# A change to a kernel

A Trainium2 kernel in raw Bass. Each change is traced through the code before it is run; then its result is given, and at the end why.

## The inputs

From the reference program:

~~~python
kernel_name = 'mk_macaron_d1_jaxref_r8_10ed35'
~~~

The reference program's inputs, by name, type and shape:

~~~text
L0_attn_x: float32 [8, 512, 128]
L0_attn_ln_w: float32 [128]
L0_attn_ln_b: float32 [128]
L0_attn_tmk: float32 [128]
L0_attn_tmv: float32 [128]
L0_attn_tmr: float32 [128]
L0_attn_decay_w: float32 [128]
L0_attn_Wk: float32 [128, 128]
L0_attn_Wv: float32 [128, 128]
L0_attn_Wr: float32 [128, 128]
L0_attn_Wo: float32 [128, 128]
L0_ffn_wf: float32 [128, 128]
L0_ffn_uf: float32 [128, 128]
L0_ffn_bf: float32 [128]
L0_ffn_wi: float32 [128, 128]
L0_ffn_ui: float32 [128, 128]
L0_ffn_bi: float32 [128]
L0_ffn_wc: float32 [128, 128]
L0_ffn_uc: float32 [128, 128]
L0_ffn_bc: float32 [128]
L0_ffn_wo: float32 [128, 128]
L0_ffn_uo: float32 [128, 128]
L0_ffn_bo: float32 [128]
L0_ffn_in_c: float32 [128]
~~~

## The kernel

This version passes the check below. Lines that stand in the diff are not repeated here, as marked.

~~~python
from contextlib import ExitStack
import concourse.bass as bass
from concourse import mybir
F32 = mybir.dt.float32
F32R = mybir.dt.float32r
ALU = mybir.AluOpType
ACT = mybir.ActivationFunctionType
P = 128
T = 8
N = 512
NT = N // P
HALF = N // 2
EPS = 1e-5
WEIGHTS = ["wi", "wc", "wf", "wo", "ui", "uc", "uf", "uo", "Wk", "Wv", "Wr", "Wo"]
VECTORS = ["bi", "bc", "bf", "in_c", "decay_w", "ln_w", "ln_b", "tmk", "tmv", "tmr"]
GATES = 3
def macaron_kernel(nc, x, out, weights, vectors, bo):
    ctx = ExitStack()
    with ctx:
        def sb(name, shape, dt=F32):
            return ctx.enter_context(nc.sbuf_tensor(name, shape, dt))
        def sem(name):
# ... lines 23 to 35 stand in the diff
        ident = sb("ident", [P, P])
# ... lines 37 to 50 stand in the diff
        a = sb("a", [P, N])
        a_hi, a_lo = sb("a_hi", [P, 2, N + 2], F32R), sb("a_lo", [P, 2, N + 2], F32R)
        k_sb, kv, s_sb = sb("k_sb", [P, N]), sb("kv", [P, N]), sb("s_sb", [P, N])
# ... lines 54 to 60 stand in the diff
        S = {}
        def s(name):
            if name not in S:
                S[name] = sem(name)
            return S[name]
        V = {n: v_cols[:, i:i + 1] for i, n in enumerate(VECTORS)}
        gate_bias = [V["bi"], V["bc"], V["bf"]]
        gate_fn = [ACT.Sigmoid, ACT.Tanh, ACT.Sigmoid]
        def wait(eng, name, value):
            if isinstance(value, int) and value <= 0:
                return
            eng.wait_ge(s(name), value)
        def run_slots(eng, slot, first, loop_from, loop_to, last):
            for i in range(first, loop_from):
                slot(i, i % 2)
            if loop_to > loop_from:
                assert (loop_to - loop_from) % 2 == 0 and loop_from % 2 == 0
                if LOOPS:
                    with eng.Fori(loop_from, loop_to - 1, 2) as i:
                        slot(i, 0)
                        slot(i + 1, 1)
                else:
                    for i in range(loop_from, loop_to):
                        slot(i, i % 2)
            for i in range(loop_to, last):
                slot(i, i % 2)
# ... lines 87 to 130 stand in the diff
                wait(act, "sc0", t + 1)
                wait(act, "t0", t - 1)
                normalise(y_rows[:, par], X[:, t], 0, par, 1, 3, "y0")
            def hi0(t, par):
# ... lines 135 to 142 stand in the diff
            def slot0(t, par):
                for hf in range(2):
                    cols = slice(hf * HALF, (hf + 1) * HALF)
                    for g in range(GATES):
                        wait(act, f"gate1_mm{hf}", GATES * t + g + 1)
                        wait(act, f"ig1_{hf}" if g < 2 else f"fc1_{hf}", t)
                        sc_e.activation(gate[:, g, cols], ps_half[hf][g][:, :HALF], gate_fn[g],
                                        bias=gate_bias[g]).then_inc(s(f"gate1_{hf}"), 1)
# ... lines 151 to 205 stand in the diff
                    sc_e.activation(x_hi[:, qpar], ps_t[:], ACT.Copy).then_inc(s("x2_hi"), 1)
                if nxt:
                    z1(t + 1, qpar)
                    a1(t + 1, qpar)
                if before:
                    for g in range(GATES):
                        wait(act, "gate2_mm", GATES * tp + g + 1)
                        wait(act, "ig2" if g < 2 else "fc2", tp)
                        sc_e.activation(gate[:, g], ps_gate[g][:], gate_fn[g],
                                        bias=gate_bias[g]).then_inc(s("gate2"), 1)
                    wait(act, "xo2_mm", tp + 1)
                    sc_e.activation(flat(XO[:, tp]), ps_r[:], ACT.Copy).then_inc(s("xo2"), 1)
# ... lines 218 to 228 stand in the diff
            g_e.memset(ident[:], 0.0).then_inc(s("pool_init"), 1)
            g_e.memset(minus_half[:], -0.5).then_inc(s("pool_init"), 1)
            g_e.memset(ones_row[:], 1.0).then_inc(s("ones_ready"), 1)
            pool.wait_ge(s("pool_init"), 2)
            g_e.affine_select(out=ident[:], in_=ident[:], compare_op=ALU.not_equal, fill=1.0,
                              base=0, pattern=[[-1, P]], channel_multiplier=1).then_inc(s("ident_ready"), 1)
            def chain(ops, own, t, done_at):
                for n, op in enumerate(ops):
                    i = op()
                    if n + 1 in done_at:
                        i.then_inc(s(done_at[n + 1]), 1)
                        if n + 1 < len(ops):
                            wait(pool, done_at[n + 1], t + 1)
                    else:
                        i.then_inc(s(own), 1)
# ... lines 244 to 274 stand in the diff
                wait(pool, "mv0", t + 1)
# ... lines 276 to 282 stand in the diff
                    wait(pool, f"c1_{hf}", t)
                    g_e.tensor_tensor(ig[:, cols], gate[:, 0, cols], gate[:, 1, cols],
# ... lines 285 to 320 stand in the diff
            def stats(src, ln, t, par, own, done, used):
                wait(dve, used, t - 1)
                for n in range(NT):
                    i = v_e.bn_stats(bn[:, ln, par, n], src[:, n])
                i.then_inc(s(own), 1)
                wait(dve, own, t + 1)
                for n in range(NT):
                    i = v_e.bn_aggr(mv[:, ln, par, n], bn[:, ln, par, n])
                i.then_inc(s(done), 1)
            def stats0(t, par):
                if isinstance(t, int) and t >= T:
                    return
                stats(X[:, t], 0, t, par, "bn0", "mv0", "sc0")
            def lo0(t, par):
# ... lines 335 to 358 stand in the diff
            dve.wait_ge(s("x_loaded"), 16 * (T - 2))
            stats0(2, 0)
            def slot0(t, par):
                for hf in range(2):
                    cols = slice(hf * HALF, (hf + 1) * HALF)
                    wait(dve, f"gate1_{hf}", GATES * (t + 1))
                    v_e.tensor_tensor(fc[:, cols], gate[:, 2, cols], c[:, cols], ALU.mult).then_inc(s(f"fc1_{hf}"), 1)
                    wait(dve, f"fc1_{hf}", t + 1)
                    wait(dve, f"ig1_{hf}", t + 1)
                    v_e.tensor_tensor(c[:, cols], fc[:, cols], ig[:, cols], ALU.add).then_inc(s(f"c1_{hf}"), 1)
                    wait(dve, f"c1_{hf}", t + 1)
                    v_e.tensor_copy(c_hi[:, cols], c[:, cols]).then_inc(s(f"c1_hi{hf}"), 1)
                    wait(dve, f"c1_hi{hf}", t + 1)
                    v_e.tensor_tensor(c_lo[:, cols], c[:, cols], c_hi[:, cols].bitcast(F32),
                                      ALU.subtract).then_inc(s(f"c1_lo{hf}"), 1)
                    if hf == 0:
# ... lines 375 to 393 stand in the diff
            def split_a(t, par):
                wait(dve, "a", t + 1)
                wait(dve, "r_mm", t - 1)
# ... lines 397 to 411 stand in the diff
                    v_e.tensor_tensor(kv[:], ps_v[:], k_sb[:], ALU.mult).then_inc(s("kv"), 1)
                    wait(dve, "kv", t + 1)
                    wait(dve, "o_mm", t)
                    v_e.tensor_tensor_scan(s_sb[:], decay[:, 0:1].to_broadcast([P, N]), kv[:], 0.0,
                                           ALU.mult, ALU.add).then_inc(s("scan"), 1)
                    wait(dve, "o_mm", t + 1)
                    wait(dve, "r", t + 1)
                    wait(dve, "t3", t)
                    v_e.tensor_tensor(ro[:], ps_o[:], r_sb[:], ALU.mult).then_inc(s("ro"), 1)
                if before:
                    wait(dve, "x2_hi", tp + 1)
                    v_e.tensor_tensor(x_lo[:, qpar], ps_t[:], x_hi[:, qpar].bitcast(F32), ALU.subtract).then_inc(s("x2_lo"), 1)
                if now:
                    wait(dve, "t3", t + 1)
                    wait(dve, "res1", t + 1)
                    v_e.tensor_tensor(flat(X[:, t]), ps_o[:], flat(res[:, par]), ALU.add).then_inc(s("x2"), 1)
                if nxt:
                    split_a(t + 1, qpar)
                if now:
                    wait(dve, "x2", t + 1)
                    stats(X[:, t], 2, t, par, "bn2", "mv2", "sc2")
                if before:
                    wait(dve, "gate2", GATES * (tp + 1))
                    v_e.tensor_tensor(fc[:], gate[:, 2], c[:], ALU.mult).then_inc(s("fc2"), 1)
                    wait(dve, "fc2", tp + 1)
                    wait(dve, "ig2", tp + 1)
                    v_e.tensor_tensor(c[:], fc[:], ig[:], ALU.add).then_inc(s("c2"), 1)
                    wait(dve, "c2", tp + 1)
# ... lines 440 to 462 stand in the diff
            def product3(dst, w_hi, w_lo, r_hi, r_lo, start, stop):
                t_e.matmul(dst, w_hi, r_hi, start=start, stop=False)
                t_e.matmul(dst, w_lo, r_hi, start=False, stop=False)
                return t_e.matmul(dst, w_hi, r_lo, start=False, stop=stop)
            def transpose4(dst, src):
# ... lines 468 to 493 stand in the diff
                    rows = slice(n * P, (n + 1) * P)
                    product3(dst[:, rows], c_hi[:, rows], c_lo[:, rows], wc_hi[:, 3], wc_lo[:, 3], True, False)
                    i = t_e.matmul(dst[:, rows], ones_row[:], bo_row[:], start=False, stop=True)
                i.then_inc(s(done), 1)
            t0(0, 0)
            pe.wait_ge(s("wx_ready"), 1)
            pe.wait_ge(s("wc_ready"), 1)
            pe.wait_ge(s("c_init"), 3)
            pe.wait_ge(s("ones_ready"), 1)
            def slot0(t, par):
                wait(pe, "x0_lo", t + 1)
                for hf in range(2):
                    cols = slice(hf * HALF, (hf + 1) * HALF)
                    wait(pe, f"c1_lo{hf}", t)
# ... lines 508 to 528 stand in the diff
                transpose4(ps_t, z_rows[:, par]).then_inc(s("t1"), 1)
            def mixed(dst, j, par, done):
                row, prev = slice(2, N + 2), slice(1, N + 1)
                product3(dst, mix_hi[:, 2 * j], mix_lo[:, 2 * j], a_hi[:, par, row], a_lo[:, par, row], True, False)
                product3(dst, mix_hi[:, 2 * j + 1], mix_lo[:, 2 * j + 1], a_hi[:, par, prev], a_lo[:, par, prev],
                         False, True).then_inc(s(done), 1)
# ... lines 535 to 542 stand in the diff
                now = not (isinstance(t, int) and t >= T)
                nxt = not (isinstance(t, int) and t + 1 >= T)
                before = not (isinstance(t, int) and t < 1)
                if now:
                    wait(pe, "a_lo", t + 1)
                    wait(pe, "k", t)
                    mixed(ps_k[:], 0, par, "k_mm")
                    wait(pe, "kv", t)
                    mixed(ps_v[:], 1, par, "v_mm")
                    wait(pe, "xo2", t - 1)
# ... lines 553 to 559 stand in the diff
                    transpose4(ps_t, y_rows[:, qpar]).then_inc(s("t2"), 1)
                    wait(pe, "c2_lo", tp)
                    for g in range(GATES):
                        wait(pe, "gate2", GATES * (tp - 1) + g + 1 if not isinstance(t, int) or tp else 0)
                        product3(ps_gate[g][:], wc_hi[:, g], wc_lo[:, g], c_hi[:], c_lo[:], True, False)
                if now:
                    wait(pe, "ro", t + 1)
                    transpose4(ps_o, ro.rearrange("p (n d) -> p n d", n=NT)).then_inc(s("t3"), 1)
                if nxt:
                    t1(t + 1, qpar)
                if before:
                    wait(pe, "x2_lo", tp + 1)
                    for g in range(GATES):
                        product3(ps_gate[g][:], wx_hi[:, g], wx_lo[:, g], x_hi[:, qpar], x_lo[:, qpar], False, True)\
                            .then_inc(s("gate2_mm"), 1)
                    wait(pe, "r", t + 1 if not isinstance(t, int) else min(t + 1, T))
                    project_rows(ps_r, qpar, "xo2_mm")
            run_slots(pe, slot1, 0, 2, 6, T + 1)
            pe.wait_ge(s("c2_lo"), T)
            final_c(bank[1], "cuo2_mm")
LOOPS = False
_WEIGHTS = {"wi": "L0_ffn_wi", "wc": "L0_ffn_wc", "wf": "L0_ffn_wf", "wo": "L0_ffn_wo",
            "ui": "L0_ffn_ui", "uc": "L0_ffn_uc", "uf": "L0_ffn_uf", "uo": "L0_ffn_uo",
            "Wk": "L0_attn_Wk", "Wv": "L0_attn_Wv", "Wr": "L0_attn_Wr", "Wo": "L0_attn_Wo"}
_VECTORS = {"bi": "L0_ffn_bi", "bc": "L0_ffn_bc", "bf": "L0_ffn_bf", "in_c": "L0_ffn_in_c",
            "decay_w": "L0_attn_decay_w", "ln_w": "L0_attn_ln_w", "ln_b": "L0_attn_ln_b",
            "tmk": "L0_attn_tmk", "tmv": "L0_attn_tmv", "tmr": "L0_attn_tmr"}
def kernel(**inputs):
    import numpy as np
    import concourse.bacc as bacc
# ... lines 590 to 601 stand in the diff
~~~

## The check

Each version is built for the chip and then run in the instruction-level simulator with its race detector on. The run must end, and the outputs must be finite and agree with the reference within bounds. A version can fail by a data race, a semaphore race, a deadlock, NaN or inf, wrong values, a read of memory that it has not written, or a refusal by the build. The simulator fills memory that was never written with NaN and refuses most reads of bytes that still belong to an earlier tile.

## Change 1, to the kernel above

~~~diff
--- before.py
+++ after.py
@@ -23,13 +23,12 @@
             return ctx.enter_context(nc.semaphore(name))
         X = sb("X", [P, T, NT, P])
         XO = sb("XO", [P, T, NT, P])
-        w_raw = sb("w_raw", [P, len(WEIGHTS), P])
+        w_t = sb("w_t", [P, len(WEIGHTS), P])
         wx_hi, wx_lo = sb("wx_hi", [P, 4, P], F32R), sb("wx_lo", [P, 4, P], F32R)
         wc_hi, wc_lo = sb("wc_hi", [P, 4, P], F32R), sb("wc_lo", [P, 4, P], F32R)
         mix = sb("mix", [P, 6, P])
         mix_hi, mix_lo = sb("mix_hi", [P, 6, P], F32R), sb("mix_lo", [P, 6, P], F32R)
-        wo_attn = sb("wo_attn", [P, P])
-        v_rows, v_cols = sb("v_rows", [len(VECTORS), P]), sb("v_cols", [P, len(VECTORS)])
+        v_cols = sb("v_cols", [P, len(VECTORS)])
         bo_row, ones_row = sb("bo_row", [1, P]), sb("ones_row", [1, P])
         tm_cols = sb("tm_cols", [P, 6])
         decay = sb("decay", [P, 1])
@@ -37,14 +36,13 @@
         minus_half = sb("minus_half", [P, NT])
         bn = sb("bn", [P, 3, 2, NT, 6])
         mv = sb("mv", [P, 3, 2, NT, 2])
-        sc = sb("sc", [P, 3, 2, 12, NT])
+        sc = sb("sc", [P, 3, 2, 8, NT])
         y_rows = sb("y_rows", [P, 2, NT, P])
-        x_hi, x_lo = sb("x_hi", [P, 2, N], F32R), sb("x_lo", [P, 2, N], F32R)
+        x_hi, x_lo = sb("x_hi", [P, T, N], F32R), sb("x_lo", [P, T, N], F32R)
         gate = sb("gate", [P, GATES, N])
         ig, fc, c = sb("ig", [P, N]), sb("fc", [P, N]), sb("c", [P, N])
         c_hi, c_lo = sb("c_hi", [P, N], F32R), sb("c_lo", [P, N], F32R)
         cuo = sb("cuo", [P, NT, P])
-        h = sb("h", [P, 2, NT, P])
         x1 = sb("x1", [P, 2, NT, P])
         z_rows = sb("z_rows", [P, 2, NT, P])
         res = sb("res", [P, 2, NT, P])
@@ -54,7 +52,7 @@
         r_sb, ro = sb("r_sb", [P, N]), sb("ro", [P, N])
         bank = [ctx.enter_context(nc.psum_tensor(f"bank{i}", [P, N], F32)) for i in range(8)]
         ps_t = bank[0]
-        ps_xo = bank[1]
+        ps_xo = bank[1:3]
         ps_half = [bank[2:5], bank[5:8]]
         ps_k, ps_v, ps_r, ps_o = bank[1], bank[2], bank[3], bank[4]
         ps_gate = bank[5:8]
@@ -87,44 +85,37 @@
         def flat(tile):
             return tile.rearrange("p n d -> p (n d)")
         block = ctx.enter_context(nc.Block())
-        def load_weight(eng, name):
-            i = WEIGHTS.index(name)
-            eng.dma_start(w_raw[:, i, :], weights[name]).then_inc(s(f"w_loaded{i // 4}"), 16)
+        def load_weights(eng, group):
+            eng.dma_start(w_t[:, 4 * group:4 * group + 4], weights[:, 4 * group:4 * group + 4]).then_inc(s(f"w{group}_loaded"), 16)
         @block.sync
         def _(sp):
-            xr = x.rearrange("t (n p) d -> t p n d", p=P)
-            orr = out.rearrange("t (n p) d -> t p n d", p=P)
-            sp.dma_start(X[:, 0], xr[0]).then_inc(s("x0_loaded"), 16)
-            for name in WEIGHTS[0:4]:
-                load_weight(sp, name)
-            sp.dma_start(X[:, 1], xr[1]).then_inc(s("x1_loaded"), 16)
+            sp.dma_start(X[:, 0], x[0]).then_inc(s("x0_loaded"), 16)
+            load_weights(sp, 0)
+            sp.dma_start(X[:, 1], x[1]).then_inc(s("x1_loaded"), 16)
             for t in range(2, T):
-                sp.dma_start(X[:, t], xr[t]).then_inc(s("x_loaded"), 16)
-            for name in WEIGHTS[8:12]:
-                load_weight(sp, name)
+                sp.dma_start(X[:, t], x[t]).then_inc(s("x_loaded"), 16)
+            load_weights(sp, 2)
             def store(t, _):
                 wait(sp, "out_ready", t + 1)
-                sp.dma_start(orr[t], X[:, t]).then_inc(s("stored"), 16)
+                sp.dma_start(out[t], X[:, t]).then_inc(s("stored"), 16)
             for t in range(T):
                 store(t, 0)
             sp.wait_ge(s("stored"), 16 * T)
         @block.scalar
         def _(act):
             sc_e = nc.scalar
-            for i, name in enumerate(VECTORS):
-                act.dma_start(v_rows[i:i + 1, :], vectors[name].rearrange("(a n) -> a n", a=1)).then_inc(s("v_loaded"), 16)
-            act.dma_start(bo_row[:], bo.rearrange("(a n) -> a n", a=1)).then_inc(s("v_loaded"), 16)
-            for name in WEIGHTS[4:8]:
-                load_weight(act, name)
+            act.dma_start(v_cols[:], vectors).then_inc(s("v_loaded"), 16)
+            load_weights(act, 1)
+            act.dma_start(bo_row[:], bo.rearrange("(a n) -> a n", a=1)).then_inc(s("bo_loaded"), 16)
             def normalise(dst, src, ln, par, scale_at, bias_at, done):
                 for n in range(NT):
                     i = sc_e.activation(dst[:, n], src[:, n], ACT.Identity,
                                         scale=sc[:, ln, par, scale_at, n:n + 1], bias=sc[:, ln, par, bias_at, n:n + 1])
                 i.then_inc(s(done), 1)
-            act.wait_ge(s("wx_t"), 1)
-            sc_e.activation(flat(wx_hi[:]), bank[1][:], ACT.Copy).then_inc(s("wx_hi"), 1)
-            act.wait_ge(s("wc_t"), 1)
-            sc_e.activation(flat(wc_hi[:]), bank[2][:], ACT.Copy).then_inc(s("wc_hi"), 1)
+            act.wait_ge(s("v_loaded"), 16)
+            sc_e.activation(decay[:], V["decay_w"], ACT.Sigmoid).then_inc(s("decay_ready"), 1)
+            act.wait_ge(s("w1_loaded"), 16)
+            sc_e.activation(flat(wc_hi[:]), flat(w_t[:, 4:8]), ACT.Copy).then_inc(s("wc_hi"), 1)
             def y0(t, par):
                 if isinstance(t, int) and t >= T:
                     return
@@ -135,8 +126,7 @@
                 if isinstance(t, int) and t >= T:
                     return
                 wait(act, "t0", t + 1)
-                wait(act, "xo1_mm", t - 1)
-                sc_e.activation(x_hi[:, par], ps_t[:], ACT.Copy).then_inc(s("x0_hi"), 1)
+                sc_e.activation(x_hi[:, t], ps_t[:], ACT.Copy).then_inc(s("x0_hi"), 1)
             y0(0, 0)
             hi0(0, 0)
             y0(1, 1)
@@ -151,55 +141,55 @@
                     if hf == 0:
                         hi0(t + 1, 1 - par)
                 y0(t + 2, par)
+            run_slots(act, slot0, 0, 2, T - 2, T)
+            def xo1(t):
                 wait(act, "xo1_mm", t + 1)
-                sc_e.activation(flat(XO[:, t]), ps_xo[:], ACT.Copy).then_inc(s("xo1"), 1)
-            run_slots(act, slot0, 0, 2, T - 2, T)
-            wait(act, "cuo1_mm", 1)
-            sc_e.activation(flat(cuo[:]), bank[1][:], ACT.Copy).then_inc(s("cuo1"), 1)
-            act.wait_ge(s("tm_ready"), 1)
-            act.wait_ge(s("wa_t"), 1)
-            for j in range(3):
-                for prev in range(2):
-                    i = sc_e.activation(mix[:, 2 * j + prev], bank[2][:, j * P:(j + 1) * P], ACT.Copy,
-                                        scale=tm_cols[:, 2 * j + prev:2 * j + prev + 1])
-            i.then_inc(s("mix_ready"), 1)
-            sc_e.activation(wo_attn[:], bank[2][:, 3 * P:], ACT.Copy).then_inc(s("wo_ready"), 1)
-            sc_e.activation(decay[:], V["decay_w"], ACT.Sigmoid).then_inc(s("decay_ready"), 1)
-            def tanh1(t, par):
+                sc_e.activation(flat(XO[:, t]), ps_xo[t % 2][:], ACT.Copy).then_inc(s("xo1"), 1)
+            def tanh1(t):
                 wait(act, "hpre1", t + 1)
-                sc_e.activation(flat(h[:, par]), flat(h[:, par]), ACT.Tanh).then_inc(s("h1"), 1)
+                sc_e.activation(flat(XO[:, t]), flat(XO[:, t]), ACT.Tanh).then_inc(s("h1"), 1)
             def z1(t, par):
                 wait(act, "sc1", t + 1)
                 wait(act, "t1", t - 1)
-                normalise(z_rows[:, par], x1[:, par], 1, par, 7, 8, "z1")
-                wait(act, "sc1b", t + 1)
-                wait(act, "x2", t - 1)
-                normalise(res[:, par], x1[:, par], 1, par, 9, 10, "res1")
+                normalise(z_rows[:, par], x1[:, par], 1, par, 1, 3, "z1")
             def a1(t, par):
                 wait(act, "t1", t + 1)
                 wait(act, "a_lo", t)
                 sc_e.activation(a[:], ps_t[:], ACT.Identity, scale=V["ln_w"], bias=V["ln_b"]).then_inc(s("a"), 1)
-            tanh1(0, 0)
+            xo1(0)
+            wait(act, "cuo1_mm", 1)
+            sc_e.activation(flat(cuo[:]), bank[3][:], ACT.Copy).then_inc(s("cuo1"), 1)
+            xo1(1)
+            tanh1(0)
+            xo1(2)
+            xo1(3)
+            tanh1(1)
+            xo1(4)
+            xo1(5)
             z1(0, 0)
+            xo1(6)
             a1(0, 0)
+            xo1(7)
             def slot1(t, par):
                 tp, qpar = t - 1, 1 - par
                 now = not (isinstance(t, int) and t >= T)
                 nxt = not (isinstance(t, int) and t + 1 >= T)
+                nxt2 = not (isinstance(t, int) and t + 2 >= T)
                 before = not (isinstance(t, int) and t < 1)
-                if nxt:
-                    tanh1(t + 1, qpar)
+                if now:
+                    wait(act, "k_mm", t + 1)
+                    wait(act, "kv", t)
+                    sc_e.activation(k_sb[:], ps_k[:], ACT.Copy).then_inc(s("k"), 1)
                 if before:
                     wait(act, "sc2", tp + 1)
                     wait(act, "t2", tp - 1)
                     normalise(y_rows[:, qpar], X[:, tp], 2, qpar, 1, 3, "y2")
                 if now:
-                    wait(act, "k_mm", t + 1)
-                    wait(act, "kv", t)
-                    sc_e.activation(k_sb[:], ps_k[:], ACT.Copy).then_inc(s("k"), 1)
                     wait(act, "r_mm", t + 1)
                     wait(act, "ro", t)
                     sc_e.activation(r_sb[:], ps_r[:], ACT.Sigmoid).then_inc(s("r"), 1)
+                if nxt2:
+                    tanh1(t + 2)
                 if before:
                     wait(act, "t2", tp + 1)
                     wait(act, "xo2_mm", tp - 1)
@@ -218,11 +208,9 @@
             run_slots(act, slot1, 0, 2, 6, T + 1)
             wait(act, "cuo2_mm", 1)
             sc_e.activation(flat(cuo[:]), bank[1][:], ACT.Copy).then_inc(s("cuo2"), 1)
-            def slot2(t, par):
-                wait(act, "hpre2_even" if par == 0 else "hpre2_odd", (t - par) // 2 + 1 if isinstance(t, int) else t)
-                sc_e.activation(flat(h[:, par]), flat(h[:, par]), ACT.Tanh).then_inc(s("h2"), 1)
             for t in range(T):
-                slot2(t, t % 2)
+                wait(act, f"hpre2_{t % 2}", t // 2 + 1)
+                sc_e.activation(flat(XO[:, t]), flat(XO[:, t]), ACT.Tanh).then_inc(s("h2"), 1)
         @block.gpsimd
         def _(pool):
             g_e = nc.gpsimd
@@ -244,31 +232,23 @@
                         wait(pool, own, (len(ops) - len(done_at)) * t + n + 1 - sum(d <= n for d in done_at))
             def scalars(ln, t, par, own, done, used):
                 mean, var = mv[:, ln, par, :, 0], mv[:, ln, par, :, 1]
-                q = [sc[:, ln, par, i] for i in range(12)]
+                q = [sc[:, ln, par, i] for i in range(8)]
                 wait(pool, used, t - 1)
-                chain([
-                    lambda: g_e.tensor_scalar(q[0], var, 1.0, EPS, ALU.mult, ALU.add),
+                by, plus = (1.0 + EPS, EPS * EPS) if ln == 1 else (1.0, EPS)
+                ops = [
+                    lambda: g_e.tensor_scalar(q[0], var, by, plus, ALU.mult, ALU.add),
                     lambda: g_e.tensor_tensor(q[1], q[0], minus_half[:], ALU.pow),
-                    lambda: g_e.tensor_tensor(q[2], mean, q[1], ALU.mult),
-                    lambda: g_e.tensor_scalar(q[3], q[2], -1.0, 0.0, ALU.mult, ALU.add),
-                ], own, t, {4: done})
-            def scalars1(t, par):
-                mean, var = mv[:, 1, par, :, 0], mv[:, 1, par, :, 1]
-                q = [sc[:, 1, par, i] for i in range(12)]
-                wait(pool, "res1", t - 1)
-                chain([
-                    lambda: g_e.tensor_scalar(q[0], var, 1.0, EPS, ALU.mult, ALU.add),
-                    lambda: g_e.tensor_tensor(q[1], q[0], minus_half[:], ALU.pow),
-                    lambda: g_e.tensor_tensor(q[2], var, q[1], ALU.mult),
+                    lambda: g_e.tensor_scalar(q[2], mean, -1.0, 0.0, ALU.mult, ALU.add),
                     lambda: g_e.tensor_tensor(q[3], q[2], q[1], ALU.mult),
-                    lambda: g_e.tensor_scalar(q[4], q[3], 1.0, EPS, ALU.mult, ALU.add),
-                    lambda: g_e.tensor_tensor(q[5], q[4], minus_half[:], ALU.pow),
-                    lambda: g_e.tensor_scalar(q[6], mean, -1.0, 0.0, ALU.mult, ALU.add),
-                    lambda: g_e.tensor_tensor(q[7], q[1], q[5], ALU.mult),
-                    lambda: g_e.tensor_tensor(q[8], q[6], q[7], ALU.mult),
-                    lambda: g_e.tensor_scalar(q[9], q[1], 1.0, 1.0, ALU.mult, ALU.add),
-                    lambda: g_e.tensor_tensor(q[10], q[6], q[1], ALU.mult),
-                ], "own1", t, {9: "sc1", 11: "sc1b"})
+                ]
+                if ln == 1:
+                    ops += [
+                        lambda: g_e.tensor_scalar(q[4], var, 1.0, EPS, ALU.mult, ALU.add),
+                        lambda: g_e.tensor_tensor(q[7], q[4], minus_half[:], ALU.pow),
+                        lambda: g_e.tensor_tensor(q[6], q[2], q[7], ALU.mult),
+                        lambda: g_e.tensor_scalar(q[5], q[7], 1.0, 1.0, ALU.mult, ALU.add),
+                    ]
+                chain(ops, own, t, {4: done, 8: "sc1b"} if ln == 1 else {4: done})
             def sc0(t, par):
                 if isinstance(t, int) and t >= T:
                     return
@@ -276,7 +256,24 @@
                 scalars(0, t, par, "own0", "sc0", "y0")
             for t in range(2):
                 sc0(t, t % 2)
+            def mix_part(t):
+                if t in (1, 2, 3):
+                    j = t - 1
+                    for prev in range(2):
+                        i = g_e.tensor_scalar(mix[:, 2 * j + prev], w_t[:, 8 + j], tm_cols[:, 2 * j + prev:2 * j + prev + 1],
+                                              0.0, ALU.mult, ALU.add)
+                    if j == 2:
+                        i.then_inc(s("mix_ready"), 1)
+                if t == 5:
+                    g_e.tensor_scalar(flat(mix_hi[:]), flat(mix[:]), 1.0, 0.0, ALU.mult, ALU.add).then_inc(s("mix_hi"), 1)
+                if t == 6:
+                    pool.wait_ge(s("mix_hi"), 1)
+                    g_e.tensor_tensor(flat(mix_lo[:]), flat(mix[:]), flat(mix_hi[:]).bitcast(F32), ALU.subtract).then_inc(s("mix_lo"), 1)
+            pool.wait_ge(s("w2_loaded"), 16)
+            pool.wait_ge(s("tm_ready"), 1)
             def slot0(t, par):
+                if t == 5:
+                    pool.wait_ge(s("mix_ready"), 1)
                 for hf in range(2):
                     cols = slice(hf * HALF, (hf + 1) * HALF)
                     wait(pool, f"gate1_{hf}", GATES * t + 2)
@@ -285,36 +282,54 @@
                                       ALU.mult).then_inc(s(f"ig1_{hf}"), 1)
                     if hf == 0:
                         sc0(t + 2, par)
+                        mix_part(t)
             run_slots(pool, slot0, 0, 2, T - 2, T)
-            def hpre(t, par, done, h_read):
-                wait(pool, h_read, t - 1)
-                g_e.tensor_tensor(flat(h[:, par]), flat(XO[:, t]), flat(cuo[:]), ALU.add).then_inc(s(done), 1)
+            def hpre(t, done):
+                g_e.tensor_tensor(flat(XO[:, t]), flat(XO[:, t]), flat(cuo[:]), ALU.add).then_inc(s(done), 1)
+            def res1(t, par):
+                wait(pool, "sc1b", t + 1)
+                wait(pool, "x2", t - 1)
+                for n in range(NT):
+                    i = g_e.tensor_scalar(res[:, par, n], x1[:, par, n], sc[:, 1, par, 5, n:n + 1],
+                                          sc[:, 1, par, 6, n:n + 1], ALU.mult, ALU.add)
+                i.then_inc(s("res1"), 1)
             wait(pool, "cuo1", 1)
-            hpre(0, 0, "hpre1", "x1")
+            wait(pool, "xo1", 2)
+            hpre(1, "hpre1")
             wait(pool, "mv1", 1)
-            scalars1(0, 0)
-            hpre(1, 1, "hpre1", "x1")
+            scalars(1, 0, 0, "own1", "sc1", "res1")
+            res1(0, 0)
+            wait(pool, "xo1", 3)
+            hpre(2, "hpre1")
+            wait(pool, "mv1", 2)
+            scalars(1, 1, 1, "own1", "sc1", "res1")
             def slot1(t, par):
                 tp, qpar = t - 1, 1 - par
                 nxt = not (isinstance(t, int) and t + 1 >= T)
                 nxt2 = not (isinstance(t, int) and t + 2 >= T)
+                nxt3 = not (isinstance(t, int) and t + 3 >= T)
                 before = not (isinstance(t, int) and t < 1)
                 if before:
                     wait(pool, "mv2", tp + 1)
                     scalars(2, tp, qpar, "own2", "sc2", "y2")
                 if nxt:
-                    wait(pool, "mv1", t + 2)
-                    scalars1(t + 1, qpar)
+                    res1(t + 1, qpar)
+                if nxt3:
+                    if isinstance(t, int):
+                        wait(pool, "xo1", t + 4)
+                    hpre(t + 3, "hpre1")
                 if nxt2:
-                    hpre(t + 2, par, "hpre1", "x1")
+                    wait(pool, "mv1", t + 3)
+                    wait(pool, "z1", t + 1)
+                    scalars(1, t + 2, par, "own1", "sc1", "res1")
                 if before:
                     wait(pool, "gate2", GATES * tp + 2)
                     wait(pool, "c2", tp)
                     g_e.tensor_tensor(ig[:], gate[:, 0], gate[:, 1], ALU.mult).then_inc(s("ig2"), 1)
-            run_slots(pool, slot1, 0, 2, 6, T + 1)
+            run_slots(pool, slot1, 0, 2, 4, T + 1)
             wait(pool, "cuo2", 1)
             for t in range(0, T, 2):
-                hpre(t, 0, "hpre2_even", "out_ready")
+                hpre(t, "hpre2_0")
         @block.vector
         def _(dve):
             v_e = nc.vector
@@ -335,24 +350,28 @@
                 if isinstance(t, int) and t >= T:
                     return
                 wait(dve, "x0_hi", t + 1)
-                v_e.tensor_tensor(x_lo[:, par], ps_t[:], x_hi[:, par].bitcast(F32),
+                v_e.tensor_tensor(x_lo[:, t], ps_t[:], x_hi[:, t].bitcast(F32),
                                   ALU.subtract).then_inc(s("x0_lo"), 1)
             v_e.memset(a_hi[:, :, 0:2].bitcast(F32), 0.0)
             v_e.memset(a_lo[:, :, 0:2].bitcast(F32), 0.0).then_inc(s("pad_ready"), 1)
             dve.wait_ge(s("x0_loaded"), 16)
             stats0(0, 0)
-            dve.wait_ge(s("v_t"), 1)
-            v_e.tensor_copy(v_cols[:], bank[3][:, 0:len(VECTORS)]).then_inc(s("v_ready"), 1)
-            dve.wait_ge(s("v_ready"), 1)
+            dve.wait_ge(s("v_loaded"), 16)
             v_e.tensor_copy(c[:], V["in_c"].to_broadcast([P, N])).then_inc(s("c_init"), 1)
             dve.wait_ge(s("c_init"), 1)
             v_e.tensor_copy(c_hi[:], c[:]).then_inc(s("c_init"), 1)
             dve.wait_ge(s("c_init"), 2)
             v_e.tensor_tensor(c_lo[:], c[:], c_hi[:].bitcast(F32), ALU.subtract).then_inc(s("c_init"), 1)
+            dve.wait_ge(s("w0_loaded"), 16)
+            v_e.tensor_copy(flat(wx_hi[:]), flat(w_t[:, 0:4])).then_inc(s("wx_hi"), 1)
             dve.wait_ge(s("wx_hi"), 1)
-            v_e.tensor_tensor(flat(wx_lo[:]), bank[1][:], flat(wx_hi[:]).bitcast(F32), ALU.subtract).then_inc(s("wx_ready"), 1)
+            v_e.tensor_tensor(flat(wx_lo[:]), flat(w_t[:, 0:4]), flat(wx_hi[:]).bitcast(F32), ALU.subtract).then_inc(s("wx_ready"), 1)
             dve.wait_ge(s("wc_hi"), 1)
-            v_e.tensor_tensor(flat(wc_lo[:]), bank[2][:], flat(wc_hi[:]).bitcast(F32), ALU.subtract).then_inc(s("wc_ready"), 1)
+            v_e.tensor_tensor(flat(wc_lo[:]), flat(w_t[:, 4:8]), flat(wc_hi[:]).bitcast(F32), ALU.subtract).then_inc(s("wc_ready"), 1)
+            for j, name in enumerate(("tmk", "tmv", "tmr")):
+                v_e.tensor_copy(tm_cols[:, 2 * j:2 * j + 1], V[name])
+                i = v_e.tensor_scalar(tm_cols[:, 2 * j + 1:2 * j + 2], V[name], -1.0, 1.0, ALU.mult, ALU.add)
+            i.then_inc(s("tm_ready"), 1)
             lo0(0, 0)
             dve.wait_ge(s("x1_loaded"), 16)
             stats0(1, 1)
@@ -375,19 +394,11 @@
                         lo0(t + 1, 1 - par)
                 stats0(t + 3, 1 - par)
             run_slots(dve, slot0, 0, 2, T - 4, T)
-            for j, name in enumerate(("tmk", "tmv", "tmr")):
-                v_e.tensor_copy(tm_cols[:, 2 * j:2 * j + 1], V[name])
-                i = v_e.tensor_scalar(tm_cols[:, 2 * j + 1:2 * j + 2], V[name], -1.0, 1.0, ALU.mult, ALU.add)
-            i.then_inc(s("tm_ready"), 1)
-            dve.wait_ge(s("mix_ready"), 1)
-            v_e.tensor_copy(flat(mix_hi[:]), flat(mix[:])).then_inc(s("mix_hi"), 1)
-            dve.wait_ge(s("mix_hi"), 1)
-            v_e.tensor_tensor(flat(mix_lo[:]), flat(mix[:]), flat(mix_hi[:]).bitcast(F32), ALU.subtract).then_inc(s("mix_lo"), 1)
-            dve.wait_ge(s("decay_ready"), 1)
             def front1(t, par):
                 wait(dve, "h1", t + 1)
                 wait(dve, "res1", t - 1)
-                v_e.scalar_tensor_tensor(out=flat(x1[:, par]), in0=flat(h[:, par]), scalar=0.5, in1=flat(X[:, t]),
+                wait(dve, "z1", t - 1)
+                v_e.scalar_tensor_tensor(out=flat(x1[:, par]), in0=flat(XO[:, t]), scalar=0.5, in1=flat(X[:, t]),
                                          op0=ALU.mult, op1=ALU.add).then_inc(s("x1"), 1)
                 wait(dve, "x1", t + 1)
                 stats(x1[:, par], 1, t, par, "bn1", "mv1", "sc1b")
@@ -397,15 +408,16 @@
                 v_e.tensor_copy(a_hi[:, par, 2:], a[:]).then_inc(s("a_hi"), 1)
                 wait(dve, "a_hi", t + 1)
                 v_e.tensor_tensor(a_lo[:, par, 2:], a[:], a_hi[:, par, 2:].bitcast(F32), ALU.subtract).then_inc(s("a_lo"), 1)
+            dve.wait_ge(s("cuo1"), 1)
+            dve.wait_ge(s("xo1"), 1)
+            v_e.tensor_tensor(flat(XO[:, 0]), flat(XO[:, 0]), flat(cuo[:]), ALU.add).then_inc(s("hpre1"), 1)
             front1(0, 0)
-            split_a(0, 0)
             def slot1(t, par):
                 tp, qpar = t - 1, 1 - par
                 now = not (isinstance(t, int) and t >= T)
                 nxt = not (isinstance(t, int) and t + 1 >= T)
+                nxt2 = not (isinstance(t, int) and t + 2 >= T)
                 before = not (isinstance(t, int) and t < 1)
-                if nxt:
-                    front1(t + 1, qpar)
                 if now:
                     wait(dve, "k", t + 1)
                     wait(dve, "v_mm", t + 1)
@@ -440,23 +452,27 @@
                     v_e.tensor_copy(c_hi[:], c[:]).then_inc(s("c2_hi"), 1)
                     wait(dve, "c2_hi", tp + 1)
                     v_e.tensor_tensor(c_lo[:], c[:], c_hi[:].bitcast(F32), ALU.subtract).then_inc(s("c2_lo"), 1)
+                if nxt2:
+                    front1(t + 2, par)
             dve.wait_ge(s("cuo1_mm"), 1)
             v_e.tensor_copy(c[:], V["in_c"].to_broadcast([P, N])).then_inc(s("c_init"), 1)
             dve.wait_ge(s("c_init"), 4)
             v_e.tensor_copy(c_hi[:], c[:]).then_inc(s("c_init"), 1)
             dve.wait_ge(s("c_init"), 5)
             v_e.tensor_tensor(c_lo[:], c[:], c_hi[:].bitcast(F32), ALU.subtract).then_inc(s("c_init"), 1)
+            front1(1, 1)
+            split_a(0, 0)
             run_slots(dve, slot1, 0, 2, 6, T + 1)
             dve.wait_ge(s("cuo2"), 1)
-            def slot2(t, par):
-                if par == 0:
-                    wait(dve, "out_ready", t)
-                    v_e.tensor_tensor(flat(h[:, 1]), flat(XO[:, t + 1]), flat(cuo[:]), ALU.add).then_inc(s("hpre2_odd"), 1)
+            def hpre2(t):
+                v_e.tensor_tensor(flat(XO[:, t]), flat(XO[:, t]), flat(cuo[:]), ALU.add).then_inc(s("hpre2_1"), 1)
+            hpre2(1)
+            for t in range(T):
+                if t % 2 == 0 and t + 3 < T:
+                    hpre2(t + 3)
                 wait(dve, "h2", t + 1)
-                v_e.scalar_tensor_tensor(out=flat(X[:, t]), in0=flat(h[:, par]), scalar=0.5, in1=flat(X[:, t]),
+                v_e.scalar_tensor_tensor(out=flat(X[:, t]), in0=flat(XO[:, t]), scalar=0.5, in1=flat(X[:, t]),
                                          op0=ALU.mult, op1=ALU.add).then_inc(s("out_ready"), 1)
-            for t in range(T):
-                slot2(t, t % 2)
         @block.tensor
         def _(pe):
             t_e = nc.tensor
@@ -468,26 +484,17 @@
                 for n in range(NT):
                     i = t_e.transpose(dst[:, n * P:(n + 1) * P], src[:, n], ident[:])
                 return i
-            def transpose_weights(first, dst, done):
-                transpose4(dst, w_raw[:, first:first + 4]).then_inc(s(done), 1)
             pe.wait_ge(s("ident_ready"), 1)
-            pe.wait_ge(s("w_loaded0"), 64)
-            transpose_weights(0, bank[1], "wx_t")
-            pe.wait_ge(s("v_loaded"), 16 * (len(VECTORS) + 1))
-            nv = len(VECTORS)
-            t_e.transpose(bank[3][:, 0:nv], v_rows[:], ident[0:nv, 0:nv]).then_inc(s("v_t"), 1)
-            pe.wait_ge(s("w_loaded1"), 64)
-            transpose_weights(4, bank[2], "wc_t")
             def t0(t, par):
                 if isinstance(t, int) and t >= T:
                     return
                 wait(pe, "y0", t + 1)
                 wait(pe, "x0_lo", t)
                 transpose4(ps_t, y_rows[:, par]).then_inc(s("t0"), 1)
-            def project_rows(dst, par, done):
+            def project_rows(dst, t, done):
                 for n in range(NT):
                     rows = slice(n * P, (n + 1) * P)
-                    i = product3(dst[:, rows], x_hi[:, par, rows], x_lo[:, par, rows], wx_hi[:, 3], wx_lo[:, 3], True, True)
+                    i = product3(dst[:, rows], x_hi[:, t, rows], x_lo[:, t, rows], wx_hi[:, 3], wx_lo[:, 3], True, True)
                 i.then_inc(s(done), 1)
             def final_c(dst, done):
                 for n in range(NT):
@@ -508,21 +515,23 @@
                     for g in range(GATES):
                         wait(pe, f"gate1_{hf}", GATES * (t - 1) + g + 1 if not isinstance(t, int) or t else 0)
                         dst = ps_half[hf][g][:, :HALF]
-                        product3(dst, wx_hi[:, g], wx_lo[:, g], x_hi[:, par, cols], x_lo[:, par, cols], True, False)
+                        product3(dst, wx_hi[:, g], wx_lo[:, g], x_hi[:, t, cols], x_lo[:, t, cols], True, False)
                         product3(dst, wc_hi[:, g], wc_lo[:, g], c_hi[:, cols], c_lo[:, cols], False, True)\
                             .then_inc(s(f"gate1_mm{hf}"), 1)
                     if hf == 0:
                         t0(t + 1, 1 - par)
-                wait(pe, "xo1", t)
-                project_rows(ps_xo, par, "xo1_mm")
             run_slots(pe, slot0, 0, 2, T - 2, T)
+            def xo1(t):
+                wait(pe, "xo1", t - 1)
+                project_rows(ps_xo[t % 2], t, "xo1_mm")
+            pe.wait_ge(s("gate1_1"), GATES * T)
+            xo1(0)
             pe.wait_ge(s("c1_lo0"), T)
             pe.wait_ge(s("c1_lo1"), T)
-            pe.wait_ge(s("xo1"), T)
-            final_c(bank[1], "cuo1_mm")
-            pe.wait_ge(s("w_loaded2"), 64)
-            pe.wait_ge(s("gate1_0"), GATES * T)
-            transpose_weights(8, bank[2], "wa_t")
+            pe.wait_ge(s("bo_loaded"), 16)
+            final_c(bank[3], "cuo1_mm")
+            for t in range(1, 6):
+                xo1(t)
             def t1(t, par):
                 wait(pe, "z1", t + 1)
                 wait(pe, "x2_lo", t - 1)
@@ -535,8 +544,9 @@
             t1(0, 0)
             pe.wait_ge(s("pad_ready"), 1)
             pe.wait_ge(s("mix_lo"), 1)
-            pe.wait_ge(s("wo_ready"), 1)
-            pe.wait_ge(s("cuo1"), 1)
+            xo1(6)
+            xo1(7)
+            pe.wait_ge(s("xo1"), T)
             pe.wait_ge(s("c_init"), 6)
             def slot1(t, par):
                 tp, qpar = t - 1, 1 - par
@@ -553,7 +563,7 @@
                     mixed(ps_r[:], 2, par, "r_mm")
                     wait(pe, "scan", t + 1)
                     wait(pe, "x2", t)
-                    t_e.matmul(ps_o[:], wo_attn[:], s_sb[:], start=True, stop=True).then_inc(s("o_mm"), 1)
+                    t_e.matmul(ps_o[:], w_t[:, 11], s_sb[:], start=True, stop=True).then_inc(s("o_mm"), 1)
                 if before:
                     wait(pe, "y2", tp + 1)
                     wait(pe, "a", t + 1 if not isinstance(t, int) else min(t + 1, T))
@@ -590,12 +600,13 @@
     from concourse.bass_utils import run_bass_kernel_spmd
     nc = bacc.Bacc("TRN2", target_bir_lowering=False, num_devices=1)
     arrays = {}
-    def dram(name):
-        arrays[name] = np.ascontiguousarray(inputs[name])
+    def dram(name, array):
+        arrays[name] = np.ascontiguousarray(array)
         return nc.dram_tensor(name, arrays[name].shape, mybir.dt.from_np(arrays[name].dtype), kind="ExternalInput").ap()
-    x = dram("L0_attn_x")
-    out = nc.dram_tensor("out", arrays["L0_attn_x"].shape, F32, kind="ExternalOutput").ap()
-    macaron_kernel(nc, x, out, {k: dram(n) for k, n in _WEIGHTS.items()},
-                   {k: dram(n) for k, n in _VECTORS.items()}, dram("L0_ffn_bo"))
+    x = dram("x", inputs["L0_attn_x"].reshape(T, NT, P, P).transpose(0, 2, 1, 3))
+    weights = dram("weights", np.stack([inputs[_WEIGHTS[k]] for k in WEIGHTS]).transpose(2, 0, 1))
+    vectors = dram("vectors", np.stack([inputs[_VECTORS[k]] for k in VECTORS], axis=1))
+    out = nc.dram_tensor("out", (T, P, NT, P), F32, kind="ExternalOutput").ap()
+    macaron_kernel(nc, x, out, weights, vectors, dram("bo", inputs["L0_ffn_bo"]))
     r = run_bass_kernel_spmd(nc, [arrays], core_ids=[0])
-    return r.results[0]["out"]
+    return np.ascontiguousarray(r.results[0]["out"].transpose(0, 2, 1, 3)).reshape(T, N, P)
~~~

### Trace

1. Hunks in order.
- Buffers: `w_raw` becomes `w_t`. `wo_attn`, `v_rows` and `h` go. `sc` shrinks to 8 rows and `x_hi`/`x_lo` grow to T slots. `ps_xo` becomes banks 1 and 2.
- Loads: one DMA per weight group (`w0_loaded` to `w2_loaded`), `v_loaded` at 16, new `bo_loaded`.
- ACT: decay and `wc_hi` come from SBUF. The XO copies leave slot0. Tanh runs in place on XO, and `z1` loses the res part.
- Pool: new `scalars`, `mix_part`, `hpre` in place, and `res1`.
- DVE: v_cols copy gone, wx_hi, tm_cols early, own `hpre1` for XO[0], `front1(t + 2)`, phase-3 odd adds.
- PE: weight transposes gone. `xo1` after slot0, cuo in bank 3, `w_t[:, 11]` in o_mm.
- Host: arrays transposed before and after.

2. Host layouts. The weights stack is [12, row, col], and `.transpose(2, 0, 1)` gives [col, 12, row], which is W transposed. That is what the PE transposes gave. `vectors` is [128, 10], matching `v_cols`. x becomes [t, p, n, d] and the return inverts it. Shapes and orders agree.

3. Space, in bytes per partition. X and XO take 32768, x_hi/x_lo 32768, weights and mixes about 23.5 K, and the remainder about 62 K. The total is near 150 K, far below the roughly 208 K usable.

4. Removed waits at the start. Is `decay` ready for the scan without `decay_ready`? ACT writes decay, then `wc_hi`, and DVE does `dve.wait_ge(s("wc_hi"), 1)`. ACT is strict FIFO by the Trainium skill's ScalarE queue rule, so decay precedes that increment. `w_t[:, 11]` on PE is covered by `mix_lo`, which Pool raises after `w2_loaded`. `bo_row` has its own wait. The `tm_cols` writes reach Pool through `tm_ready`.

5. Does the start deadlock? Pool runs sc0(0) and sc0(1) before waiting on `tm_ready`. DVE needs wx_hi (its own) and wc_hi (ACT, before y0), so tm_ready is raised. Then lo0(0,0) needs x0_hi, which needs t0 and y0(0), and that needs sc0 = 1. All are reachable.

6. mix_part. At t = 1, 2, 3 two Pool ops write mix pairs, and the last raises `mix_ready`. Slot 5 waits on it and writes mix_hi. Slot 6 waits for mix_hi and writes mix_lo. The same partitions are read and written, so each Q7 core stays in its own share, in order. The Trainium skill does not say how Pool rounds into F32R, so a small doubt on precision remains.

7. PSUM. xo1(0) writes bank 1, unused in phase 1. final_c writes bank 3 after `c1_lo0 >= 8`, which follows gate1_0 = 24, the last read of banks 2 to 4. xo1(1) in bank 2 comes later on PE, so it is covered too. xo1(2) waits `xo1 >= 1`, the reader of bank 1; xo1(7) waits 6, the reader of xo1(5). Before slot1, `xo1 >= 8` also covers the cuo copy of bank 3, since ACT issues it before xo1(1). No bank is written over a live read.

8. Scalars for ln 1. With q1 = (var(1+EPS)+EPS²)^-0.5, the former product q1·q5 equals (var+EPS(var+EPS))^-0.5, the same value. The res scale is 1 + rsqrt(var+EPS) and its bias -mean·rsqrt, as before. In the chain for 8 ops with done at 4 and 8, op 5 at t = 0 waits own1 = 5 - 1 = 4, the true count.

9. Who raises `hpre1`? DVE: after `dve.wait_ge(s("cuo1"), 1)` and `dve.wait_ge(s("xo1"), 1)` it adds into XO[:, 0] and does `.then_inc(s("hpre1"), 1)`. Pool: after `wait(pool, "cuo1", 1)` and `wait(pool, "xo1", 2)` it runs `hpre(1, "hpre1")` on XO[:, 1] and increments the same semaphore. The reader is ACT: `tanh1(0)` waits `hpre1 >= 1` and reads and writes XO[:, 0].

10. Is Pool's first increment ordered after DVE's, or after ACT's wait? ACT issues xo1(0), cuo1, xo1(1), tanh1(0). Pool's gate is xo1 = 2, reached when xo1(1) ends, which can be before tanh1(0) passes its wait. Nothing in hpre(1) waits on a DVE event after cuo1; `mv1` is waited only after it. DVE's add likewise waits on nothing from Pool. So either increment can bring hpre1 from 0 to 1. If Pool's arrives first, tanh1(0) starts on XO[:, 0] while DVE's add is pending. DVE's gate opens one ACT copy earlier and VectorE is faster on a two-input add, so values in a typical run would be right, but no edge enforces it.

11. Later trips. tanh1(1) waits 2, which needs both increments. hpre(2) follows `mv1 >= 1` on Pool, thus h1 = 1 and DVE's increment, so tanh1(2) at 3 is single-valued. Only the wait for 1 is ambiguous.

12. Phase 2, first slots. ACT goes z1(0), xo1(6), a1(0), xo1(7). PE goes t1(0), mix_lo, xo1(6), xo1(7), so it progresses. DVE front1(1,1) needs h1 = 2. Pool then finds mv1 = 2. DVE slot1(0) ends with front1(2,0), waiting h1 = 3, res1 = 1, z1 = 1. h1 = 3 comes from hpre(2). Pool slot1(0) runs res1(1), hpre(3) at xo1 = 4, and then mv1 = 3. No cycle. A middle trip, t = 4: hpre(7) waits xo1 = 8, and scalars(1, 6, 0) waits mv1 = 7 and z1 = 5. At t = 5 hpre stops, and t = 6 and 7 skip the `scalars(1, t + 2, par, ...)` block too.

13. x_hi reuse in phase 2. ACT writes x_hi[:, qpar] after t2, which PE issues after all xo1 projections, so those reads are finished. XO[:, tp] is rewritten by xo2 after x2 of that step, later than front1's read.

14. Phase 3. Pool raises `hpre2_0` for the even tiles and DVE raises `hpre2_1` for 1, 3, 5, 7. Each semaphore has one producer. ACT waits t//2 + 1, which matches, and each XO tile is separate. DVE adds tile t + 3 before waiting h2 for t, with no cycle.

15. Weighing. Layouts, banks, counts and space hold. The one fault is the shared `hpre1`: unordered increments from DVE and Pool can each satisfy `tanh1(0)`'s wait for 1. The possible data race on XO[:, 0] is its consequence, so the forecast is that the semaphore race is reported first.

Verdict before the run: it fails with a semaphore race (chance of passing: 10 in 100).

### Result

The version failed with a semaphore race.

~~~text
SemaphoreRace: Pool (I-747) increments semaphore 128:hpre1 from 1 to 2 and is not ordered after Activation (I-295)'s wait for it >= 1, which can be met by DVE (I-1309) (incremented it to 1) and also by this update: on hardware the wait may pass after either.
~~~

## Trying a fix

Steps 9 and 10 found it: I-747 is Pool's `hpre(1, "hpre1")`, I-1309 DVE's add into XO[:, 0], I-295 the wait of `tanh1(0)` for 1. Pool's increment must follow DVE's, so Pool waits for `hpre1` at 1 first.

~~~diff
--- before.py
+++ after.py
@@ -296,4 +296,5 @@
             wait(pool, "cuo1", 1)
             wait(pool, "xo1", 2)
+            wait(pool, "hpre1", 1)
             hpre(1, "hpre1")
             wait(pool, "mv1", 1)
~~~

Only DVE can now raise `hpre1` to 1, and Pool's increments all follow that one, so each count names one tile. DVE's add waits for `cuo1` and `xo1` alone, neither of which needs `hpre(1, "hpre1")`, so no cycle appears. `hpre2_0` and `hpre2_1` already have one producer each. A second fault behind the first, or the F32R rounding on Pool, is the remaining risk, and it looks small. Chance of passing: 87 in 100.

The patched version deadlocked.

~~~text
DeadlockException: Deadlock detected!
simulate(): machine quiescent with 12 timeline(s) still parked — deadlock:
  Core 0: DVE waits for PL, PL waits for DVE.
  Core 0: DVE is stuck at I-1419 (TensorTensor, kernel.py:451): ig2 (Sem149) is 0 and must be >= 1. PL I-848 (TensorTensor, kernel.py:329) would add 1, but comes 9 instructions after I-831, where PL is stuck; 7 more instructions would add to it.
  Core 0: PL is stuck at I-831 (EventSemaphore, just before kernel.py:239): mv1 (Sem167) is 3 and must be >= 4. DVE I-1438 (BNStatsAggregate, kernel.py:344) would add 1, but comes 13 instructions after I-1419, where DVE is stuck; 4 more instructions would add to it.
  Core 0: PE is stuck at I-2430 (EventSemaphore, just before kernel.py:567): scan (Sem190) is 2 and must be >= 3. DVE I-1444 (TensorScalarPtr, kernel.py:428) would add 1, but comes 17 instructions after I-1419, where DVE is st
~~~

### A second try, on top of the first

The first fault is gone, and a deadlock that it hid now shows. DVE's slot 1 stands at I-1419, which needs `ig2` at 1. Pool raises it with I-848, at the end of its slot 1, but stands at I-831: `wait(pool, "mv1", t + 3)` asks for 4 at t = 1. The fourth `mv1` comes from `front1(t + 2, par)`, tile 3, which the change put at the end of DVE's slot, behind the `ig2` wait. At t = 0 no `ig2` is asked, so slot 0 passed. PE's wait for `scan` follows from DVE's stop; the message is cut there. Pool has to raise `ig2` before it waits for that `mv1`. Moving the `nxt2` block behind the `ig2` product does so and leaves DVE's order as the change wants it.

~~~diff
--- before.py
+++ after.py
@@ -320,12 +320,12 @@
                         wait(pool, "xo1", t + 4)
                     hpre(t + 3, "hpre1")
+                if before:
+                    wait(pool, "gate2", GATES * tp + 2)
+                    wait(pool, "c2", tp)
+                    g_e.tensor_tensor(ig[:], gate[:, 0], gate[:, 1], ALU.mult).then_inc(s("ig2"), 1)
                 if nxt2:
                     wait(pool, "mv1", t + 3)
                     wait(pool, "z1", t + 1)
                     scalars(1, t + 2, par, "own1", "sc1", "res1")
-                if before:
-                    wait(pool, "gate2", GATES * tp + 2)
-                    wait(pool, "c2", tp)
-                    g_e.tensor_tensor(ig[:], gate[:, 0], gate[:, 1], ALU.mult).then_inc(s("ig2"), 1)
             run_slots(pool, slot1, 0, 2, 4, T + 1)
             wait(pool, "cuo2", 1)
~~~

Before its `ig2` product in slot t Pool now needs only `gate2`, which rests on `z1(t + 1, qpar)` and so on scalars of slot t - 1. DVE then reaches `front1`, whose `h1`, `res1` and `z1` counts need nothing of Pool's moved block. Totals of `own1`, `sc1` and `sc1b` stay the same. A race on a reused buffer later in phase 2 or 3, or a value fault not yet reached, remains possible but less likely. Chance of passing: 85 in 100.

The patched version passed the check.

The pass shows that both cures suffice in the simulator; the patched version was not run on a chip. The pass followed both hunks, and the first alone ended only the race. "Pool now needs only `gate2`" is false: the `mv2`, `x2` and `c2` waits also stand before the product. "need nothing of Pool's moved block" holds for slot t only: `z1` rests on its earlier slots. Given up: Pool's add on `XO[:, 1]` beside DVE's on `XO[:, 0]`.

## Why change 1 failed

The deciding rule is that a wait which can be met by either update may pass after either, unless the later one is ordered behind the wait or behind the increments it counted. The starting kernel raised `hpre1` from Pool alone, in tile order, so 1 always meant tile 0.

The second fault has its own rule: an engine must not put a wait in front of an increment on which that wait's own producer depends. The starting kernel kept to it, since DVE ran `front1(t + 1, qpar)` at the head of its slot, before that slot's wait for `ig2`.

The Trainium skill's overview says engines run in parallel and synchronize only through semaphores, so on a chip Tanh could start on `XO[:, 0]` beside or before DVE's add. Change 1 as written would also stop at the deadlock, so wrong outputs from this race could be seen only once that is cured (not run).

The trace in hindsight. The forecast was right, by the right cause. Steps 9 and 10 decided it. Step 11 also holds: Pool's later increment follows DVE's through `mv1`, and Pool's own earlier one in Pool's order.

Step 12 is false in "No cycle", and so is step 15 in "The one fault". The run of the first try showed the deadlock between Pool's wait for `mv1` and DVE's wait for `ig2` once the race was cured. The step traced t = 0 and t = 4 without following `ig2`.

Step 3 is false in "the remainder about 62 K": the printed shapes give 58484 bytes. The total of 147572 bytes, with 65536 and 23552 for the other parts, still fits "near 150 K".

The message confirms that in the simulated order DVE's increment came first. Step 6's doubt about F32R rounding on Pool is settled for the simulator only, since the patched version keeps that code. Step 10's expectation of right values is not run.

To carry over. When one tile of a series moves to another engine but keeps incrementing the old counting semaphore, check for each wait whether the other engine's increment can supply the count first; a count names a tile only if every increment that the wait does not count is ordered after the wait or after the increments that it counts.
